# A change to a kernel

A Trainium2 kernel in raw Bass. Each change is traced through the code before it is run; then its result is given, and at the end why.

## The inputs

From the reference program:

~~~python
kernel_name = 'mk_vit_tower_d1_tok_img768_r4_74b2d3'
~~~

The reference program's inputs, by name, type and shape:

~~~text
x: float32 [128, 3, 128, 128]
L0_tok_conv_w: float32 [196, 3, 3, 3]
L0_tok_conv_b: float32 [196]
L0_tok_score_w: float32 [3]
L0_tok_embed_w: float32 [3, 192]
L0_tok_embed_b: float32 [192]
L0_attn_Wq: float32 [192, 256]
L0_attn_Wk: float32 [192, 256]
L0_attn_Wv: float32 [192, 256]
L0_attn_Wo: float32 [256, 192]
L0_attn_Wg: float32 [192, 192]
L0_ffn_router_w: float32 [8, 192]
L0_ffn_router_b: float32 [8]
L0_ffn_expert_w: float32 [8, 192, 192]
L0_ffn_expert_b: float32 [8, 192]
~~~

## The kernel

This version passes the check below. Parts that the changes do not touch are left out, as marked.

~~~python
from contextlib import ExitStack
from types import SimpleNamespace
import numpy as np
import concourse.bass as bass
from concourse import mybir
ALU = mybir.AluOpType
ACT = mybir.ActivationFunctionType
AX = mybir.AxisListType
RED = bass.bass_isa.ReduceOp
F32 = mybir.dt.float32
BF16 = mybir.dt.bfloat16
P = 128
H = W = 128
C = 3
S = 196
SC = S // 2
PW = W + 2
TAPS = 9
PLANES = 12
KROWS = TAPS * PLANES + 2
LOGIT_SCALE = 2.0 ** 64
ONES_PAIR = float(np.array([0x3F803F80], np.uint32).view(np.float32)[0])
NF = 13
NSUM = 5
CROWS = P
GROUPS = [2] * (W // 2 - 1) + [1, 1]
STARTS = [sum(GROUPS[:k]) for k in range(len(GROUPS))]
NG = len(GROUPS)
SLOTS = 5
RING = 13
assert NG % SLOTS == 0 and NG % RING == 0
SLICES = (10, 16, 23, 29, 36, 42, 49, 55)
PE_AT = dict(t3=0, t1=3, router=4, qk=(7, 12), total=7, scores=(17, 20, 23, 26), sums=(30, 31, 32, 33), t2=37,
             out=(41, 46), h=50, experts=[s + q for s in SLICES for q in range(4)], prep=(12, 22, 34))
ACT_AT = dict(xt=2, ct1=5, elu=(9, 14), router=9, scores=(19, 21, 24, 27), e=26, ct2=39, gate=(43, 48))
DVE_AT = dict(copy=5, router1=10, keep=13, elu=(15, 20), router2=16, pmax=17, negm=25, y=38, gated=(49, 54), h1=57,
              aggregate=59, x2=63, mix=[s + 8 + r for s in SLICES for r in range(2)], prep=(8, 16, 28, 40))
def constants():
    keep = np.ones((KROWS, 2), np.float32)
    q3 = np.array([(r % PLANES) >= 9 for r in range(TAPS * PLANES)] + [False, True])
    keep[:, 0] = ~q3
    keep[:, 1] = q3
    sel = np.zeros((P, NSUM), np.float32)
    for r in range(P):
        if r % 32 < 12:
            sel[r, (r % 32) % 4] = 1.0
        elif r % 32 == 12:
            sel[r, 4] = 1.0
    tri = np.triu(np.ones((SC, SC), np.float32))
    return keep, sel, np.eye(P, dtype=np.float32), tri
class Steps:
    def __init__(self, eng, sem, base=0):
        self.eng, self.sem, self.value = eng, sem, base
    def __call__(self, ins):
        ins.then_inc(self.sem, 1)
        self.value = self.value + 1
        self.eng.wait_ge(self.sem, self.value)
def need(eng, sem, value):
    if isinstance(value, int) and value <= 0:
        return
    eng.wait_ge(sem, value)
def image(i, par, shift):
    return i + (par + shift) // 2, (par + shift) % 2
def by_dve(k):
    return k % 12 == 5
def made(k):
    return by_dve(k), sum(1 for j in range(k + 1) if by_dve(j) == by_dve(k))
N_DVE = sum(1 for k in range(NG) if by_dve(k))
N_ACT = NG - N_DVE
assert not by_dve(NG - 1)
def segment_sums(nc, ctx, x, conv_w108, conv_b, score_w, keep_d, sel_d, pad_d, psum, tot):
    B = x.shape[0]
    x_v = x.rearrange("b c h w -> b h c w")
    def sb(name, shape, dt):
        return ctx.enter_context(nc.sbuf_tensor(name, shape, dt))
    def sem(name):
        return ctx.enter_context(nc.semaphore(name))
# ... lines 78 to 85 left out
    fs = sb("fs", [P, 2, 32, W], BF16)
    pmax = sb("pmax", [P, 2], F32)
    imax = sb("imax", [P, 2], F32)
    negm = sb("negm", [P, 2], F32)
    onehot = sb("onehot", [P, RING, 2, S], BF16)
    negmx = sb("negmx", [P, RING, 2], F32)
# ... lines 92 to 100 left out
    wB = sb("wB", [P, S], BF16)
    keep = sb("keep", [P, 2], F32)
    sel = sb("sel", [P, NSUM], F32)
    accs = sb("accs", [P, 2, S], F32)
# ... lines 105 to 109 left out
    ct = sb("ct", [SC, 2, 2, CROWS], F32)
    sums = sb("sums", [SC, 2, 2 * NSUM], F32)
    consts_in = sem("consts_in")
    borders_out = sem("borders_out")
# ... lines 114 to 137 left out
    tot_ready = sem("tot_ready")
    tot_copied = sem("tot_copied")
    x_v = x.rearrange("b c h w -> b h c w")
    pad_v = [pad_d[p, :, 0:(H + 2) * PW].rearrange("q (h w) -> h q w", w=PW)[1:H + 1] for p in range(2)]
    def sp_load_x(sp, n, par):
        need(sp, feats_ready, 2 * n + par - 1)
        sp.dma_start(xin[:, par], x_v[2 * n + par]).then_inc(x_in[par], 16)
    def sp_patches(sp, n, par):
        sp.wait_ge(split_done, 2 * n + par + 1)
        sp.dma_start(pad_v[par][:, 0:9, :], xs[:, par]).then_inc(planes_out[par], 16)
        sp.dma_start(pad_v[par][:, 9:12, :], xs[:, par, 0:3]).then_inc(planes_out[par], 16)
        sp.wait_ge(planes_out[par], n * 32 + 32)
        need(sp, image_done, 2 * n + par - 1)
        for j in range(TAPS):
            off = (j // 3) * PW + j % 3
            sp.dma_start(patches[j * PLANES:(j + 1) * PLANES, par], pad_d[par, :, off:off + H * PW]).then_inc(patches_in[par], 16)
    def sp_constants(sp):
        sp.dma_start(wrep[0:KROWS - 2], conv_w108).then_inc(consts_in, 16)
        for r in (KROWS - 2, KROWS - 1):
            sp.dma_start(wrep[r:r + 1], conv_b.rearrange("(a s) -> a s", a=1)).then_inc(consts_in, 16)
        sp.dma_start(keep[0:KROWS], keep_d).then_inc(consts_in, 16)
        sp.dma_start(sel[:, :], sel_d).then_inc(consts_in, 16)
        sp.dma_start(scw[:, :], score_w.rearrange("(a c) -> a c", a=1).to_broadcast([P, C])).then_inc(consts_in, 16)
        sp_load_x(sp, 0, 0)
        sp_load_x(sp, 0, 1)
    def sp_start(sp):
        sp.wait_ge(pool_init_done, 1)
        for p in range(2):
            for r in (0, H + 1):
                sp.dma_start(pad_d[p, :, r * PW:(r + 1) * PW], zrow[:, :]).then_inc(borders_out, 16)
            tail = pad_d.shape[2] - (H + 2) * PW
            sp.dma_start(pad_d[p, :, (H + 2) * PW:], zrow[:, 0:tail]).then_inc(borders_out, 16)
        sp.wait_ge(borders_out, 96)
        sp.wait_ge(ones_rows, 2)
        sp_patches(sp, 0, 0)
    POOL_STEPS = 9
    def zeros(m):
        return zero[:, 0:1].unsqueeze(2).to_broadcast([P, m, W])
    def pool_split(pool, n, par):
        b = 2 * n + par
        step = Steps(pool, pool_steps, b * POOL_STEPS)
        X = xin[:, par]
        x1, x2, x3 = (xs[:, par, 3 * q:3 * q + 3, 1:W + 1] for q in range(3))
# ... lines 181 to 189 left out
        pool.wait_ge(pmax_ready, b + 1)
        pool.tensor_tensor(x3, xres[:, :, :], x2, ALU.subtract).then_inc(split_done, 1)
        pool.partition_all_reduce(imax[:, par:par + 1], pmax[:, par:par + 1], P, RED.max).then_inc(imax_ready, 1)
    def pool_features(pool, n, par):
        b = 2 * n + par
        step = Steps(pool, pool_steps, b * POOL_STEPS + 5)
        X = xin[:, par]
        f1, f2, f3 = (fs[:, par, 4 * q:4 * q + 4] for q in range(3))
        pool.wait_ge(split_done, b + 1)
        pool.wait_ge(e_ready, b + 1)
        step(pool.tensor_tensor(feat[:, par, 1:4], X, feat[:, par, 0:1].to_broadcast([P, C, W]), ALU.mult))
        need(pool, image_done, b - 1)
        step(pool.tensor_tensor(f1, feat[:, par], zeros(4), ALU.add))
        step(pool.tensor_tensor(fres[:, :, :], feat[:, par], f1, ALU.subtract))
        step(pool.tensor_tensor(f2, fres[:, :, :], zeros(4), ALU.add))
        pool.tensor_tensor(f3, fres[:, :, :], f2, ALU.subtract).then_inc(feats_ready, 1)
        pool.wait_ge(feats_ready, b + 1)
    def pool_init(pool):
        pool.memset(zrow[:, :], 0.0).then_inc(pool_init_done, 1)
        pool.memset(zero[:, :], 0.0).then_inc(pool_init_done, 1)
        for p in range(2):
            pool.memset(xs[:, p], 0.0).then_inc(pool_init_done, 1)
            pool.memset(fs[:, p, 12:13], 1.0).then_inc(pool_init_done, 1)
            pool.memset(fs[:, p, 13:32], 0.0).then_inc(pool_init_done, 1)
        pool.wait_ge(pool_init_done, 8)
        pool.memset(patches[96:P, 1].bitcast(F32), ONES_PAIR).then_inc(ones_rows, 1)
        pool.wait_ge(ones_rows, 2)
        pool.wait_ge(consts_in, 96)
    LAG = SLOTS
    FIRST_SUMS = 2
    tap_rows = [patches[:, p].rearrange("q (h w) -> q h w", w=PW) for p in range(2)]
    def wait_hot(pe, b, k):
        dve_made, count = made(k)
        if dve_made:
            need(pe, hot_dve, b * N_DVE + count)
        else:
            need(pe, hot_act, b * N_ACT + count)
    def pe_logits(pe, b, par, k):
        if k >= SLOTS:
            wait_hot(pe, b, k - SLOTS)
        else:
            wait_hot(pe, b - 1, k - SLOTS + NG)
        for t in range(GROUPS[k]):
            w = STARTS[k] + t
            out = logits[k % SLOTS][:, t * S:(t + 1) * S]
            pe.matmul(out, tap_rows[par][:, :, w], wA[:, :], start=True, stop=False, skip_group_check=True)
            mm = pe.matmul(out, tap_rows[par][:, :, w], wB[:, :], start=False, stop=True, skip_group_check=True)
        mm.then_inc(logits_ready, 1)
    def pe_sums(pe, b, par, k):
        if k == 0:
            pe.wait_ge(feats_ready, b + 1)
            need(pe, acc_copied, b)
        wait_hot(pe, b, k)
        for t in range(GROUPS[k]):
            w = STARTS[k] + t
            q = w % 4
            mm = pe.matmul(acc[32 * q:32 * q + 32, 0:S], fs[:, par, :, w], onehot[:, k % RING, t],
                           start=(w < 4), stop=(w >= W - 4), skip_group_check=True)
        if k == NG - 1:
            mm.then_inc(image_done, 1)
    def pe_total(pe, b, par):
        pe.wait_ge(acc_copied, b + 1)
        for c in range(2):
            mm = pe.matmul(tot[0:SC, NSUM * c:NSUM * (c + 1)], accs[:, par, SC * c:SC * (c + 1)], sel[:, :],
                           start=True, stop=True)
        mm.then_inc(tot_ready, 1)
    def pe_group(pe, i, par, k, more):
        b = 2 * i + par
        if k + LAG < NG:
            pe_logits(pe, b, par, k + LAG)
        elif more:
            n1, par1 = image(i, par, 1)
            if k + LAG == NG:
                pe.wait_ge(patches_in[par1], n1 * (16 * TAPS) + 16 * TAPS)
            pe_logits(pe, b + 1, par1, k + LAG - NG)
        if k >= FIRST_SUMS:
            for j in range(0 if k == FIRST_SUMS else k, k + 1):
                pe_sums(pe, b, par, j)
    def pe_start(pe):
        pe.wait_ge(conv_w_ready, 1)
        pe.wait_ge(patches_in[0], 16 * TAPS)
        for k in range(LAG):
            pe_logits(pe, 0, 0, k)
    def dve_pmax(dve, b, par):
        dve.wait_ge(score_ready, b + 1)
        dve.tensor_reduce(pmax[:, par:par + 1], score[:, par], AX.X, ALU.max).then_inc(pmax_ready, 1)
    def dve_negm(dve, b, par):
        dve.wait_ge(imax_ready, b + 1)
        need(dve, enm_ready, b - 1)
        dve.tensor_scalar(negm[:, par:par + 1], imax[:, par:par + 1], -1.0, 0.0, ALU.mult, ALU.min).then_inc(negm_ready, 1)
    def dve_copy_acc(dve, b, par):
        dve.wait_ge(image_done, b + 1)
        dve.tensor_copy(accs[:, par], acc[:, 0:S]).then_inc(acc_copied, 1)
    def dve_keep(dve, b, par):
        dve.wait_ge(tot_ready, b + 1)
        need(dve, placed, b - 1)
        dve.tensor_copy(sums[:, par], tot[0:SC, 0:2 * NSUM]).then_inc(tot_copied, 1)
        need(dve, t2_done, b - 1)
        dve.tensor_scalar(ct[:, par, :, 35], tot[0:SC, 0:2 * NSUM].rearrange("p (c k) -> p c k", c=2)[:, :, 4], 0.0, None,
                          ALU.is_gt).then_inc(tot_copied, 1)
    def dve_group(dve, b, k):
        dve.wait_ge(logits_ready, b * NG + k + 1)
        m = GROUPS[k]
        src = logits[k % SLOTS][:, 0:m * S].rearrange("p (t s) -> p t s", t=m)
        dve.tensor_reduce(negmx[:, k % RING, 0:m], src, AX.X, ALU.max, negate=True).then_inc(max_ready, 1)
        if k and by_dve(k - 1):
            dve.wait_ge(max_ready, b * NG + k)
            m = GROUPS[k - 1]
            dve.scalar_tensor_tensor(
                out=onehot[:, (k - 1) % RING, 0:m], in0=logits[(k - 1) % SLOTS][:, 0:m * S].rearrange("p (t s) -> p t s", t=m),
                scalar=-1.0, in1=negmx[:, (k - 1) % RING, 0:m].unsqueeze(2).to_broadcast([P, m, S]),
                op0=ALU.mult, op1=ALU.is_equal).then_inc(hot_dve, 1)
    def dve_start(dve):
        steps = [0]
        def step(ins):
            ins.then_inc(dve_steps, 1)
            steps[0] += 1
            dve.wait_ge(dve_steps, steps[0])
# ... lines 308 to 310 left out
        K = KROWS
# ... lines 312 to 318 left out
        step(dve.scalar_tensor_tensor(out=wA[0:K], in0=w1[0:K], scalar=keep[0:K, 0:1], in1=w3k[0:K], op0=ALU.mult, op1=ALU.add))
        dve.tensor_scalar(wB[0:K], w2[0:K], keep[0:K, 0:1], None, ALU.mult).then_inc(conv_w_ready, 1)
        dve_pmax(dve, 0, 0)
        dve_negm(dve, 0, 0)
    def act_e(act, b, par):
        act.wait_ge(negm_ready, b + 1)
        need(act, placed, b - 1)
        act.activation(feat[:, par, 0], score[:, par], ACT.Exp, bias=negm[:, par:par + 1]).then_inc(e_ready, 1)
        act.activation(enm[:, par:par + 1], negm[0:SC, par:par + 1], ACT.Exp).then_inc(enm_ready, 1)
    def act_group(act, b, k):
        if by_dve(k):
            return
        act.wait_ge(max_ready, b * NG + k + 1)
        for t in range(GROUPS[k]):
            hot = act.activation(onehot[:, k % RING, t], logits[k % SLOTS][:, t * S:(t + 1) * S],
                                 ACT.Exp, bias=negmx[:, k % RING, t:t + 1])
        hot.then_inc(hot_act, 1)
    return dict(sp_constants=sp_constants, sp_start=sp_start, sp_load_x=sp_load_x, sp_patches=sp_patches,
                pool_init=pool_init, pool_split=pool_split, pool_features=pool_features,
                pe_start=pe_start, pe_group=pe_group, pe_total=pe_total,
                dve_start=dve_start, dve_pmax=dve_pmax, dve_negm=dve_negm, dve_copy_acc=dve_copy_acc, dve_keep=dve_keep,
                dve_group=dve_group, act_e=act_e, act_group=act_group,
                enm=enm, sums=sums, tot_copied=tot_copied, enm_ready=enm_ready, placed=placed,
                t2_done=t2_done, ct=ct)
DIM = 192
HEADS, HD = 4, 64
EXPERTS = 8
KC = DIM // 2
NTOK = H * W
LN_EPS = 1e-5
DEN_MIN = 1e-6
TOP_EPS = 1e-9
def layer(nc, ctx, B, wd, out_d, identity_d, tri_d, psum, seg):
    def sb(name, shape, dt=F32):
        return ctx.enter_context(nc.sbuf_tensor(name, shape, dt))
    def sem(name):
        return ctx.enter_context(nc.semaphore(name))
# ... lines 356 to 385 left out
    qk = sb("qk", [P, 2, 2 * S])
# ... lines 387 to 390 left out
    gated = sb("gated", [SC, 2, DIM])
    h1 = sb("h1", [SC, 2, 2, DIM])
# ... lines 393 to 396 left out
    x2 = sb("x2", [SC, 2, DIM])
# ... lines 398 to 415 left out
    sm = {n: sem(n) for n in names}
    for n in ("placed", "tot_copied", "t2_done"):
        sm[n] = seg[n]
    enm, sums = seg["enm"], seg["sums"]
    def wait(eng, name, value):
        if isinstance(value, int) and value <= 0:
            return
        eng.wait_ge(sm[name], value)
    G, F = psum[:, SLOTS + 1], psum[:, SLOTS + 2]
    def sp_weights(sp):
        n = [0]
        def load(dst, src):
            sp.dma_start(dst, src).then_inc(sm["weights_in"], 16)
            n[0] += 1
# ... lines 430 to 445 left out
    N_LOADS = 14
# ... lines 447 to 467 left out
    def pe_prep(pe, n):
        if n == 0:
            wait(pe, "weights_in", 16 * N_LOADS)
            wait(pe, "init_done", 12)
            wait(pe, "prep_copied", 1)
            for c in range(2):
                mm = pe.transpose(G[0:KC, 4 * c:4 * c + 4], ec[:, c * KC:(c + 1) * KC], ident[0:4, 0:4])
            mm.then_inc(sm["pe_prep"], 1)
        if n == 1:
            wait(pe, "prep_copied", 3)
            for c in range(2):
                pe.matmul(G[0:SC, 256:272], ones[0:KC, 0:SC], ecP[:, c], start=(c == 0), stop=(c == 1))
            for c in range(2):
                pe.matmul(F[0:4, 0:512], ecT[:, c], wqk[:, c], start=(c == 0), stop=(c == 1))
            for c in range(2):
                pe.matmul(G[0:4, 0:DIM], ecT[:, c], wg[:, c], start=(c == 0), stop=(c == 1))
            for h in range(HEADS):
                for c in range(2):
                    mm = pe.matmul(G[0:HD, 288 + 4 * h:292 + 4 * h], wv[:, c, h * HD:(h + 1) * HD], ecT[:, c],
                                   start=(c == 0), stop=(c == 1))
            mm.then_inc(sm["pe_prep"], 1)
        if n == 2:
            wait(pe, "prep_copied", 4)
            for h in range(HEADS):
                mm = pe.matmul(G[0:16, 0:DIM], avT[:, h], wo[:, h], start=(h == 0), stop=(h == HEADS - 1))
            mm.then_inc(sm["pe_prep"], 1)
    def dve_prep(dve, n):
        if n == 0:
# ... lines 496 to 498 left out
            st(dve.tensor_reduce(e4s[:, 0:1], e4[:, :], AX.X, ALU.add))
            st(dve.tensor_scalar(e4s[:, 1:2], e4s[:, 0:1], -1.0 / DIM, None, ALU.mult))
            dve.tensor_scalar(ec[:, :], e4[:, :], e4s[:, 1:2], None, ALU.add).then_inc(sm["prep_copied"], 1)
        if n == 1:
            wait(dve, "pe_prep", 1)
# ... lines 504 to 511 left out
        if n == 2:
            wait(dve, "pe_prep", 2)
            dve.tensor_copy(gram[:, :], G[0:SC, 256:272]).then_inc(sm["mats_ready"], 1)
            dve.tensor_copy(mqk[0:4, :], F[0:4, 0:512]).then_inc(sm["mats_ready"], 1)
            dve.tensor_copy(mout[0:4, DIM:2 * DIM], G[0:4, 0:DIM]).then_inc(sm["mats_ready"], 1)
            for h in range(HEADS):
                ins = dve.tensor_copy(avT[:, h, 4 * h:4 * h + 4], G[0:HD, 288 + 4 * h:292 + 4 * h])
            ins.then_inc(sm["prep_copied"], 1)
        if n == 3:
            wait(dve, "pe_prep", 3)
            dve.tensor_copy(mout[64:80, 0:DIM], G[0:16, 0:DIM]).then_inc(sm["mats_ready"], 1)
            dve.tensor_copy(mout[32:36, 2 * DIM:3 * DIM], e4[:, :]).then_inc(sm["mats_ready"], 1)
    Z_STEPS = 13
    def pool_z(pool, b, par):
        step = Steps(pool, sm["z_steps"], b * Z_STEPS)
        sv = sums[:, par].rearrange("p (c k) -> p c k", c=2)
        z, u = ct[:, par, :, 32:36], ct[:, par, :, 0:4]
        pool.wait_ge(seg["enm_ready"], b + 1)
        wait(pool, "tot_copied", 2 * b + 2)
        step(pool.tensor_tensor(den0[:, :], ntok[:, :], sv[:, :, 4], ALU.subtract))
        step(pool.tensor_tensor(den0[:, :], den0[:, :], enm[:, par:par + 1].to_broadcast([SC, 2]), ALU.mult))
        step(pool.tensor_tensor(den0[:, :], den0[:, :], sv[:, :, 0], ALU.add))
        step(pool.tensor_tensor(den0[:, :], den0[:, :], minus1[0:SC, :], ALU.pow))
        wait(pool, "t2_done", b - 1)
        step(pool.tensor_tensor(z[:, :, 0:3], sv[:, :, 1:4], den0[:, :].unsqueeze(2).to_broadcast([SC, 2, 3]), ALU.mult))
        for c in range(2):
            ins = pool.tensor_tensor(quad[:, c].rearrange("p (i j) -> p i j", i=4), z[:, c].unsqueeze(2).to_broadcast([SC, 4, 4]),
                                     z[:, c].unsqueeze(1).to_broadcast([SC, 4, 4]), ALU.mult)
        step(ins)
        step(pool.tensor_tensor(quad[:, :, :], quad[:, :, :], gram[:, :].unsqueeze(1).to_broadcast([SC, 2, 16]), ALU.mult))
        for m in (8, 4, 2):
            step(pool.tensor_tensor(quad[:, :, 0:m], quad[:, :, 0:m], quad[:, :, m:2 * m], ALU.add))
        step(pool.tensor_tensor(zvar[:, :], quad[:, :, 0], quad[:, :, 1], ALU.add))
        step(pool.tensor_tensor(zvar[:, :], zvar[:, :], eps[:, :], ALU.add))
        step(pool.tensor_tensor(zrstd[:, :], zvar[:, :], mhalf[:, :], ALU.pow))
        pool.tensor_tensor(u, z, zrstd[:, :].unsqueeze(2).to_broadcast([SC, 2, 4]), ALU.mult).then_inc(sm["placed"], 1)
    def pe_t1(pe, b, par):
        wait(pe, "placed", b + 1)
        wait(pe, "xt_ready", b)
        for c in range(2):
            mm = pe.transpose(G[0:CROWS, SC * c:SC * (c + 1)], ct[:, par, c], ident[0:SC, 0:SC])
        mm.then_inc(sm["t1_done"], 1)
    def act_ct1(act, b):
        wait(act, "t1_done", b + 1)
        act.copy(cT1[:, :], G[0:CROWS, 0:S]).then_inc(sm["ct1_ready"], 1)
    def pe_qk(pe, b, hp):
        wait(pe, "ct1_ready", b + 1)
        if hp == 1:
            wait(pe, "elu_ready", 2 * b + 1)
        for j in range(2):
            mm = pe.matmul(G[:, j * S:(j + 1) * S], mqk[:, 256 * j + 128 * hp:256 * j + 128 * (hp + 1)], cT1[:, :],
                           start=True, stop=True)
        mm.then_inc(sm["qk_done"], 1)
    def act_elu(act, b, hp):
        wait(act, "qk_done", 2 * b + hp + 1)
        act.activation(expx[:, hp], G[:, 0:2 * S], ACT.Exp, bias=minus1[:, 0:1]).then_inc(sm["er_ready"], 1)
    def dve_elu(dve, b, hp):
        wait(dve, "er_ready", 2 * b + hp + 1)
        dve.scalar_tensor_tensor(out=qk[:, hp], in0=G[:, 0:2 * S], scalar=1.0, in1=expx[:, hp],
                                 op0=ALU.max, op1=ALU.min).then_inc(sm["elu_ready"], 1)
    def pe_scores(pe, b, h):
        hp, r = h // 2, h % 2
        wait(pe, "elu_ready", 2 * b + 2)
        wait(pe, "at_copied", HEADS * b + h)
        rows = slice(HD * r, HD * (r + 1))
        q, k = qk[rows, hp, 0:S], qk[rows, hp, S:2 * S]
        pe.matmul(G[0:SC, 0:S], k[:, 0:SC], q, start=True, stop=True)
        pe.matmul(G[0:SC, S:S + SC], k[:, SC:S], q[:, SC:S], start=True, stop=True).then_inc(sm["at_done"], 1)
    def act_scores(act, b, h):
        wait(act, "at_done", HEADS * b + h + 1)
        act.copy(aT[:, h], G[0:SC, 0:3 * SC]).then_inc(sm["at_copied"], 1)
    def pool_mask(pool, b, h):
        wait(pool, "at_copied", HEADS * b + h + 1)
        v = aT[:, h].rearrange("p (g i) -> p g i", g=3)[:, 0:3:2]
        pool.tensor_tensor(v, v, tri[0:SC].unsqueeze(1).to_broadcast([SC, 2, SC]), ALU.mult).then_inc(sm["masked"], 1)
    def pe_sums2(pe, b, par, h):
        wait(pe, "masked", HEADS * (b + 1))
        o = [G[0:SC, 20 * c + 5 * h:20 * c + 5 * h + 5] for c in range(2)]
        pe.matmul(o[0], aT[:, h, 0:SC], ct[:, par, 0, 0:5], start=True, stop=True)
        pe.matmul(o[1], aT[:, h, SC:2 * SC], ct[:, par, 0, 0:5], start=True, stop=False)
        mm = pe.matmul(o[1], aT[:, h, 2 * SC:3 * SC], ct[:, par, 1, 0:5], start=False, stop=True)
        if h == HEADS - 1:
            mm.then_inc(sm["n_done"], 1)
    def dve_y(dve, b, par):
        wait(dve, "n_done", b + 1)
        st = Steps(dve, sm["y_steps"], 2 * b)
        num = G[0:SC, 0:40].rearrange("p (c h k) -> p c h k", c=2, h=HEADS)
        st(dve.tensor_scalar(den[:, :, :], num[:, :, :, 4], DEN_MIN, None, ALU.max))
        st(dve.reciprocal(rden[:, :, :], den[:, :, :]))
        out = ct[:, par, :, 64:80].rearrange("p c (h k) -> p c h k", h=HEADS)
        dve.tensor_tensor(out, num[:, :, :, 0:4], rden[:, :, :].unsqueeze(3).to_broadcast([SC, 2, HEADS, 4]),
                          ALU.mult).then_inc(sm["y_ready"], 1)
    def pe_t2(pe, b, par):
        wait(pe, "y_ready", b + 1)
        for c in range(2):
            mm = pe.transpose(G[0:CROWS, SC * c:SC * (c + 1)], ct[:, par, c], ident[0:SC, 0:SC])
        mm.then_inc(sm["t2_done"], 1)
    def act_ct2(act, b):
        wait(act, "t2_done", b + 1)
        act.copy(cT2[:, :], G[0:CROWS, 0:S]).then_inc(sm["ct2_ready"], 1)
    def pe_h(pe, b):
        wait(pe, "gated_ready", 2 * b + 2)
        for c in range(2):
            mm = pe.matmul(G[0:SC, DIM * c:DIM * (c + 1)], cT2[:, SC * c:SC * (c + 1)], mout[:, 2 * DIM:3 * DIM],
                           start=True, stop=True)
        mm.then_inc(sm["h_done"], 1)
    def pe_out(pe, b, c):
        wait(pe, "ct2_ready", b + 1)
        if c == 1:
            wait(pe, "gated_ready", 2 * b + 1)
        pe.matmul(G[0:SC, 0:2 * DIM], cT2[:, SC * c:SC * (c + 1)], mout[:, 0:2 * DIM],
                  start=True, stop=True).then_inc(sm["o_done"], 1)
    def act_gate(act, b, c):
        wait(act, "o_done", 2 * b + c + 1)
        act.activation(th[:, c], G[0:SC, DIM:2 * DIM], ACT.Tanh, scale=0.5).then_inc(sm["th_ready"], 1)
    def dve_gated(dve, b, c):
        wait(dve, "th_ready", 2 * b + c + 1)
        dve.scalar_tensor_tensor(out=gated[:, c], in0=th[:, c], scalar=1.0, in1=G[0:SC, 0:DIM],
                                 op0=ALU.add, op1=ALU.mult).then_inc(sm["gated_ready"], 1)
    def dve_h1(dve, b, par):
        wait(dve, "gated_ready", 2 * b + 2)
        wait(dve, "h_done", b + 1)
        dve.scalar_tensor_tensor(out=h1[:, par], in0=gated[:, :, :], scalar=0.5,
                                 in1=G[0:SC, 0:2 * DIM].rearrange("p (c d) -> p c d", c=2),
                                 op0=ALU.mult, op1=ALU.add).then_inc(sm["h1_ready"], 1)
        wait(dve, "h1_ready", b + 1)
        for c in range(2):
            dve.bn_stats(bns[:, c], h1[:, par, c]).then_inc(sm["var_steps"], 1)
        wait(dve, "var_steps", 2 * b + 2)
    def dve_aggregate(dve, b):
        for c in range(2):
            ins = dve.bn_aggr(mv[:, c], bns[:, c])
        ins.then_inc(sm["var_ready"], 1)
    def pool_rstd(pool, b):
        wait(pool, "var_ready", b + 1)
        pool.tensor_tensor(vare[:, :], mv[:, :, 1], eps[:, :], ALU.add).then_inc(sm["rstd_steps"], 1)
        wait(pool, "rstd_steps", b + 1)
        pool.tensor_tensor(rstd[:, :], vare[:, :], mhalf[:, :], ALU.pow).then_inc(sm["rstd_ready"], 1)
    def dve_x2(dve, b, par):
        wait(dve, "rstd_ready", b + 1)
        for c in range(2):
            ins = dve.tensor_scalar(x2[:, c], h1[:, par, c], mv[:, c, 0:1], rstd[:, c:c + 1], ALU.subtract, ALU.mult)
        ins.then_inc(sm["x2_ready"], 1)
    def pe_t3(pe, b):
        wait(pe, "x2_ready", b + 1)
        for kc in range(2):
            for c in range(2):
                mm = pe.transpose(G[0:KC, S * kc + SC * c:S * kc + SC * (c + 1)], x2[:, c, KC * kc:KC * (kc + 1)],
                                  ident[0:SC, 0:SC])
        mm.then_inc(sm["t3_done"], 1)
    def act_xt(act, b, par):
        wait(act, "t3_done", b + 1)
        wait(act, "ff_done", 8 * (b - 1))
        act.copy(xT[0:KC, par].rearrange("p k s -> p (k s)"), G[0:KC, 0:2 * S]).then_inc(sm["xt_ready"], 1)
    def rows_of(t, par, kc, c):
        return t[:, par, kc, SC * c:SC * (c + 1)]
    def pe_router(pe, b, par):
        wait(pe, "xt_ready", b + 1)
        wait(pe, "mixed", 16 * b)
        for c in range(2):
            for kc in range(2):
                mm = pe.matmul(F[0:SC, EXPERTS * c:EXPERTS * (c + 1)], rows_of(xT, par, kc, c), wrt[:, kc],
                               start=(kc == 0), stop=(kc == 1))
        mm.then_inc(sm["r_done"], 1)
    def dve_router1(dve, b):
        wait(dve, "r_done", b + 1)
        dve.tensor_copy(rs[:, :, 0:EXPERTS], F[0:SC, 0:2 * EXPERTS].rearrange("p (c e) -> p c e", c=2)).then_inc(sm["r_steps"], 1)
        for c in range(2):
            ins = dve.max(rs[:, c, 8:16], F[0:SC, EXPERTS * c:EXPERTS * (c + 1)])
        ins.then_inc(sm["r_steps"], 1)
        wait(dve, "r_steps", b * N_RSTEPS + 2)
        dve.tensor_tensor(rd[:, :, :], rs[:, :, 0:10], rs[:, :, 8:9].to_broadcast([SC, 2, 10]), ALU.subtract)\
           .then_inc(sm["rd_ready"], 1)
    def act_router(act, b):
        wait(act, "rd_ready", b + 1)
        act.activation(re[:, :, :], rd[:, :, :], ACT.Exp).then_inc(sm["re_ready"], 1)
    N_RSTEPS = 5
    def dve_router2(dve, b, par):
        wait(dve, "re_ready", b + 1)
        st = Steps(dve, sm["r_steps"], b * N_RSTEPS + 2)
        dve.tensor_reduce(rsum[:, :], re[:, :, 0:EXPERTS], AX.X, ALU.add)
        dve.tensor_tensor(rmask[:, :, :], rd[:, :, 0:EXPERTS], rd[:, :, 9:10].to_broadcast([SC, 2, EXPERTS]), ALU.is_ge)
        st(dve.tensor_tensor(rtop[:, :], re[:, :, 8], re[:, :, 9], ALU.add))
        dve.tensor_tensor(rw[:, :, :], rmask[:, :, :], re[:, :, 0:EXPERTS], ALU.mult)
        st(dve.scalar_tensor_tensor(out=rnorm[:, :], in0=rsum[:, :], scalar=TOP_EPS, in1=rtop[:, :], op0=ALU.mult, op1=ALU.add))
        st(dve.reciprocal(rinv[:, :], rnorm[:, :]))
        dve.tensor_tensor(wt[:, par], rw[:, :, :], rinv[:, :].unsqueeze(2).to_broadcast([SC, 2, EXPERTS]), ALU.mult)\
           .then_inc(sm["w_ready"], 1)
    def pe_experts(pe, b, par, n, q, kept):
        c, pair = n // 4, n % 4
        r, kc = q // 2, q % 2
        if q == 0:
            wait(pe, "mixed", 16 * b + 2 * n)
            if n == 0:
                wait(pe, "rd_ready", b + 1)
                wait(pe, "tot_copied", 2 * kept)
        e = 2 * pair + r
        mm = pe.matmul(F[0:SC, DIM * r:DIM * (r + 1)], rows_of(xT, par, kc, c), wff[:, kc, DIM * e:DIM * (e + 1)],
                       start=(kc == 0), stop=(kc == 1))
        if q == 3:
            mm.then_inc(sm["ff_done"], 1)
    def dve_mix(dve, b, par, n, r):
        c, pair = n // 4, n % 4
        wait(dve, "ff_done", 8 * b + n + 1)
        if n == 0 and r == 0:
            wait(dve, "w_ready", b + 1)
            wait(dve, "out_ready", 2 * b - 2)
        e, mix = 2 * pair + r, (mixa, mixb)[r]
        y, w = F[0:SC, DIM * r:DIM * (r + 1)], wt[:, par, c, e:e + 1]
        if pair:
            wait(dve, "mixed", 16 * b + 2 * n - 1 + r)
        if pair == 0 and r == 1:
            ins = dve.tensor_scalar(mix[:, par, c], y, w, None, ALU.mult)
        else:
            ins = dve.scalar_tensor_tensor(out=mix[:, par, c], in0=y, scalar=w, in1=(mix if pair else h1)[:, par, c],
                                           op0=ALU.mult, op1=ALU.add)
        ins.then_inc(sm["mixed"], 1)
    def pool_out(pool, b, par, c):
        wait(pool, "mixed", 16 * b + 8 * (c + 1))
        wait(pool, f"stored{par}", 8 * (b - par))
        pool.tensor_tensor(outb[:, par, c], mixa[:, par, c], mixb[:, par, c], ALU.add).then_inc(sm["out_ready"], 1)
    def sp_store(sp, b, par):
        wait(sp, "out_ready", 2 * b + 2)
        sp.dma_start(out_d[b].rearrange("(c p) d -> p c d", c=2), outb[:, par]).then_inc(sm[f"stored{par}"], 16)
    def sp_stored(sp):
        for par in range(2):
            wait(sp, f"stored{par}", 8 * B)
    return dict(sp_weights=sp_weights, sp_store=sp_store, sp_stored=sp_stored, pool_init=pool_init, pool_z=pool_z,
                pool_mask=pool_mask, pool_rstd=pool_rstd, pool_out=pool_out,
                pe_prep=pe_prep, pe_t1=pe_t1, pe_qk=pe_qk, pe_scores=pe_scores, pe_sums2=pe_sums2, pe_t2=pe_t2,
                pe_h=pe_h, pe_out=pe_out, pe_t3=pe_t3, pe_router=pe_router, pe_experts=pe_experts,
                act_ct1=act_ct1, act_elu=act_elu, act_scores=act_scores, act_ct2=act_ct2, act_gate=act_gate,
                act_xt=act_xt, act_router=act_router,
                dve_prep=dve_prep, dve_elu=dve_elu, dve_y=dve_y, dve_gated=dve_gated, dve_h1=dve_h1,
                dve_aggregate=dve_aggregate, dve_x2=dve_x2, dve_router1=dve_router1, dve_router2=dve_router2,
                dve_mix=dve_mix, mats_ready=sm["mats_ready"], rd_ready=sm["rd_ready"])
def build(nc, a, out_d, n_images):
    B = n_images
    with ExitStack() as ctx:
        psum = ctx.enter_context(nc.psum_tensor("psum", [P, 8, 512], F32))[:, :, :]
        pad_d = nc.dram_tensor("planes_pad", [2, PLANES, (H + 2) * PW + 60], BF16).ap()
        g = SimpleNamespace(**segment_sums(nc, ctx, a["x"], a["conv_w108"], a["conv_b"], a["score_w"], a["keep"], a["sel"],
                                           pad_d, psum, psum[:, SLOTS + 2]))
        t = SimpleNamespace(**layer(nc, ctx, B, a, out_d, a["ident"], a["tri"], psum, vars(g)))
        block = ctx.enter_context(nc.Block())
        def rounds(eng, one_round):
            def at(r):
                one_round(eng, r // 2, r % 2, r, [0 <= r - j < B for j in range(4)], r + 1 < B, r + 2 < B)
            head = min(6, B)
            for r in range(head):
                at(r)
            if B - 2 > head:
                with eng.Fori(head // 2, B // 2 - 1) as i:
                    for par in range(2):
                        one_round(eng, i, par, None, [True] * 4, True, True)
            for r in range(max(head, B - 2), B + 3):
                at(r)
        def sp_round(sp, i, par, r, does, more, more2):
            if more:
                g.sp_patches(sp, *image(i, par, 1))
            if more2:
                g.sp_load_x(sp, i + 1, par)
            if does[3]:
                t.sp_store(sp, 2 * i + par - 3, 1 - par)
        def pool_round(pool, i, par, r, does, more, more2):
            b = 2 * i + par
            if more:
                g.pool_split(pool, *image(i, par, 1))
            if r == 1:
                pool.wait_ge(t.mats_ready, 5)
            if does[1]:
                t.pool_z(pool, b - 1, 1 - par)
            if does[2]:
                for h in range(HEADS):
                    t.pool_mask(pool, b - 2, h)
            if more:
                g.pool_features(pool, *image(i, par, 1))
            if does[3]:
                t.pool_out(pool, b - 3, 1 - par, 0)
            if does[2]:
                t.pool_rstd(pool, b - 2)
            if does[3]:
                t.pool_out(pool, b - 3, 1 - par, 1)
        def pe_round(pe, i, par, r, does, more, more2):
            b = 2 * i + par
            kept = b if r is None else min(r, B)
            if r == 2:
                pe.wait_ge(t.mats_ready, 5)
            for k in range(NG):
                if does[0]:
                    g.pe_group(pe, i, par, k, more)
                if r == 0 and k in PE_AT["prep"]:
                    t.pe_prep(pe, PE_AT["prep"].index(k))
                if does[3]:
                    if k == PE_AT["t3"]:
                        t.pe_t3(pe, b - 3)
                    if k == PE_AT["router"]:
                        t.pe_router(pe, b - 3, 1 - par)
                if does[1] and k == PE_AT["total"]:
                    need(pe, t.rd_ready, b - 2)
                    g.pe_total(pe, b - 1, 1 - par)
                if does[2]:
                    if k == PE_AT["t1"]:
                        t.pe_t1(pe, b - 2, par)
                    if k in PE_AT["qk"]:
                        t.pe_qk(pe, b - 2, PE_AT["qk"].index(k))
                    if k in PE_AT["scores"]:
                        t.pe_scores(pe, b - 2, PE_AT["scores"].index(k))
                    if k in PE_AT["sums"]:
                        t.pe_sums2(pe, b - 2, par, PE_AT["sums"].index(k))
                    if k == PE_AT["t2"]:
                        t.pe_t2(pe, b - 2, par)
                    if k == PE_AT["h"]:
                        t.pe_h(pe, b - 2)
                    if k in PE_AT["out"]:
                        t.pe_out(pe, b - 2, PE_AT["out"].index(k))
                if does[3] and k in PE_AT["experts"]:
                    at = PE_AT["experts"].index(k)
                    t.pe_experts(pe, b - 3, 1 - par, at // 4, at % 4, kept)
        def act_round(act, i, par, r, does, more, more2):
            b = 2 * i + par
            for k in range(NG):
                if does[0]:
                    g.act_group(act, b, k)
                if more and k == ACT_AT["e"]:
                    g.act_e(act, b + 1, 1 - par)
                if does[2]:
                    if k == ACT_AT["ct1"]:
                        t.act_ct1(act, b - 2)
                    if k in ACT_AT["elu"]:
                        t.act_elu(act, b - 2, ACT_AT["elu"].index(k))
                    if k in ACT_AT["scores"]:
                        t.act_scores(act, b - 2, ACT_AT["scores"].index(k))
                    if k == ACT_AT["ct2"]:
                        t.act_ct2(act, b - 2)
                    if k in ACT_AT["gate"]:
                        t.act_gate(act, b - 2, ACT_AT["gate"].index(k))
                if does[3] and k == ACT_AT["xt"]:
                    t.act_xt(act, b - 3, 1 - par)
                if does[3] and k == ACT_AT["router"]:
                    t.act_router(act, b - 3)
        def dve_round(dve, i, par, r, does, more, more2):
            b = 2 * i + par
            for k in range(NG):
                if does[0]:
                    g.dve_group(dve, b, k)
                if r == 0 and k in DVE_AT["prep"]:
                    t.dve_prep(dve, DVE_AT["prep"].index(k))
                if does[1] and k == DVE_AT["copy"]:
                    g.dve_copy_acc(dve, b - 1, 1 - par)
                if does[1] and k == DVE_AT["keep"]:
                    g.dve_keep(dve, b - 1, 1 - par)
                if more and k == DVE_AT["pmax"]:
                    g.dve_pmax(dve, b + 1, 1 - par)
                if more and k == DVE_AT["negm"]:
                    g.dve_negm(dve, b + 1, 1 - par)
                if does[3] and k == DVE_AT["router1"]:
                    t.dve_router1(dve, b - 3)
                if does[3] and k == DVE_AT["router2"]:
                    t.dve_router2(dve, b - 3, 1 - par)
                if does[3] and k in DVE_AT["mix"]:
                    at = DVE_AT["mix"].index(k)
                    t.dve_mix(dve, b - 3, 1 - par, at // 2, at % 2)
                if does[2]:
                    if k in DVE_AT["elu"]:
                        t.dve_elu(dve, b - 2, DVE_AT["elu"].index(k))
                    if k == DVE_AT["y"]:
                        t.dve_y(dve, b - 2, par)
                    if k in DVE_AT["gated"]:
                        t.dve_gated(dve, b - 2, DVE_AT["gated"].index(k))
                    if k == DVE_AT["h1"]:
                        t.dve_h1(dve, b - 2, par)
                    if k == DVE_AT["aggregate"]:
                        t.dve_aggregate(dve, b - 2)
                    if k == DVE_AT["x2"]:
                        t.dve_x2(dve, b - 2, par)
        @block.sync
        def _(sp):
            g.sp_constants(sp)
            g.sp_start(sp)
            t.sp_weights(sp)
            rounds(sp, sp_round)
            t.sp_stored(sp)
        @block.gpsimd
        def _(pool):
            g.pool_init(pool)
            g.pool_split(pool, 0, 0)
            t.pool_init(pool)
            g.pool_features(pool, 0, 0)
            rounds(pool, pool_round)
        @block.tensor
        def _(pe):
            g.pe_start(pe)
            rounds(pe, pe_round)
        @block.scalar
        def _(act):
            act.preload_act_table(ACT.Exp)
            g.act_e(act, 0, 0)
            rounds(act, act_round)
        @block.vector
        def _(dve):
            g.dve_start(dve)
            rounds(dve, dve_round)
def kernel(**inputs):
# ... lines 916 to 923 left out
    aps = {n: nc.dram_tensor(f"in_{n}", v.shape, _mybir.dt.from_np(v.dtype), kind="ExternalInput").ap()
           for n, v in arrays.items()}
    out_d = nc.dram_tensor("out", (n_images, S, DIM), _mybir.dt.float32, kind="ExternalOutput").ap()
# ... lines 927 to 929 left out
def layout(given):
    keep, sel, ident, tri = constants()
    w = given["L0_tok_conv_w"].transpose(2, 3, 1, 0).reshape(TAPS, 1, C, S)
    arrays = {
# ... lines 934 to 944 left out
        "expert_b": given["L0_ffn_expert_b"],
        "keep": keep, "sel": sel, "ident": ident, "tri": tri,
    }
    return {n: np.ascontiguousarray(v) for n, v in arrays.items()}
~~~

## The check

Each version is built for the chip and then run in the instruction-level simulator with its race detector on. The run must end, and the outputs must be finite and agree with the reference within bounds. A version can fail by a data race, a semaphore race, a deadlock, NaN or inf, wrong values, a read of memory that it has not written, or a refusal by the build. The simulator fills memory that was never written with NaN and refuses most reads of bytes that still belong to an earlier tile.

## Change 1, to the kernel above

~~~diff
--- before.py
+++ after.py
@@ -29,12 +29,12 @@
 SLOTS = 5
 RING = 13
 assert NG % SLOTS == 0 and NG % RING == 0
-SLICES = (10, 16, 23, 29, 36, 42, 49, 55)
-PE_AT = dict(t3=0, t1=3, router=4, qk=(7, 12), total=7, scores=(17, 20, 23, 26), sums=(30, 31, 32, 33), t2=37,
-             out=(41, 46), h=50, experts=[s + q for s in SLICES for q in range(4)], prep=(12, 22, 34))
-ACT_AT = dict(xt=2, ct1=5, elu=(9, 14), router=9, scores=(19, 21, 24, 27), e=26, ct2=39, gate=(43, 48))
-DVE_AT = dict(copy=5, router1=10, keep=13, elu=(15, 20), router2=16, pmax=17, negm=25, y=38, gated=(49, 54), h1=57,
-              aggregate=59, x2=63, mix=[s + 8 + r for s in SLICES for r in range(2)], prep=(8, 16, 28, 40))
+SLICES = (12, 18, 25, 31, 38, 44, 50, 56)
+PE_AT = dict(t2=0, t3=3, total=3, t1=6, router=8, qk=(11, 16), out=(22, 27), h=31, scores=(34, 38, 42, 46),
+             sums=(53, 54, 55, 56), experts=[s + q for s in SLICES for q in range(4)], prep=(12, 22, 34))
+ACT_AT = dict(ct2=2, xt=5, ct1=8, router=12, elu=(14, 19), gate=(24, 29), e=26, scores=(37, 41, 45, 49))
+DVE_AT = dict(copy=5, keep=9, router1=13, router2=17, pmax=18, elu=(20, 25), negm=26, gated=(30, 35), h1=38,
+              aggregate=41, x2=47, y=63, mix=[s + 7 + r for s in SLICES for r in range(2)], prep=(8, 16, 28, 40))
 def constants():
     keep = np.ones((KROWS, 2), np.float32)
     q3 = np.array([(r % PLANES) >= 9 for r in range(TAPS * PLANES)] + [False, True])
@@ -547,7 +547,7 @@
         pool.tensor_tensor(u, z, zrstd[:, :].unsqueeze(2).to_broadcast([SC, 2, 4]), ALU.mult).then_inc(sm["placed"], 1)
     def pe_t1(pe, b, par):
         wait(pe, "placed", b + 1)
-        wait(pe, "xt_ready", b)
+        wait(pe, "xt_ready", b - 1)
         for c in range(2):
             mm = pe.transpose(G[0:CROWS, SC * c:SC * (c + 1)], ct[:, par, c], ident[0:SC, 0:SC])
         mm.then_inc(sm["t1_done"], 1)
@@ -572,7 +572,10 @@
     def pe_scores(pe, b, h):
         hp, r = h // 2, h % 2
         wait(pe, "elu_ready", 2 * b + 2)
-        wait(pe, "at_copied", HEADS * b + h)
+        if h == 0:
+            wait(pe, "h1_ready", b)
+        else:
+            wait(pe, "at_copied", HEADS * b + h)
         rows = slice(HD * r, HD * (r + 1))
         q, k = qk[rows, hp, 0:S], qk[rows, hp, S:2 * S]
         pe.matmul(G[0:SC, 0:S], k[:, 0:SC], q, start=True, stop=True)
@@ -617,7 +620,9 @@
         mm.then_inc(sm["h_done"], 1)
     def pe_out(pe, b, c):
         wait(pe, "ct2_ready", b + 1)
-        if c == 1:
+        if c == 0:
+            wait(pe, "elu_ready", min(2 * b + 4, 2 * B) if isinstance(b, int) else 2 * b + 4)
+        else:
             wait(pe, "gated_ready", 2 * b + 1)
         pe.matmul(G[0:SC, 0:2 * DIM], cT2[:, SC * c:SC * (c + 1)], mout[:, 0:2 * DIM],
                   start=True, stop=True).then_inc(sm["o_done"], 1)
@@ -654,6 +659,7 @@
         ins.then_inc(sm["x2_ready"], 1)
     def pe_t3(pe, b):
         wait(pe, "x2_ready", b + 1)
+        wait(pe, "ct2_ready", min(b + 2, B) if isinstance(b, int) else b + 2)
         for kc in range(2):
             for c in range(2):
                 mm = pe.transpose(G[0:KC, S * kc + SC * c:S * kc + SC * (c + 1)], x2[:, c, KC * kc:KC * (kc + 1)],
@@ -665,9 +671,10 @@
         act.copy(xT[0:KC, par].rearrange("p k s -> p (k s)"), G[0:KC, 0:2 * S]).then_inc(sm["xt_ready"], 1)
     def rows_of(t, par, kc, c):
         return t[:, par, kc, SC * c:SC * (c + 1)]
-    def pe_router(pe, b, par):
+    def pe_router(pe, b, par, kept):
         wait(pe, "xt_ready", b + 1)
         wait(pe, "mixed", 16 * b)
+        wait(pe, "tot_copied", 2 * kept)
         for c in range(2):
             for kc in range(2):
                 mm = pe.matmul(F[0:SC, EXPERTS * c:EXPERTS * (c + 1)], rows_of(xT, par, kc, c), wrt[:, kc],
@@ -697,14 +704,13 @@
         st(dve.reciprocal(rinv[:, :], rnorm[:, :]))
         dve.tensor_tensor(wt[:, par], rw[:, :, :], rinv[:, :].unsqueeze(2).to_broadcast([SC, 2, EXPERTS]), ALU.mult)\
            .then_inc(sm["w_ready"], 1)
-    def pe_experts(pe, b, par, n, q, kept):
+    def pe_experts(pe, b, par, n, q):
         c, pair = n // 4, n % 4
         r, kc = q // 2, q % 2
         if q == 0:
             wait(pe, "mixed", 16 * b + 2 * n)
             if n == 0:
                 wait(pe, "rd_ready", b + 1)
-                wait(pe, "tot_copied", 2 * kept)
         e = 2 * pair + r
         mm = pe.matmul(F[0:SC, DIM * r:DIM * (r + 1)], rows_of(xT, par, kc, c), wff[:, kc, DIM * e:DIM * (e + 1)],
                        start=(kc == 0), stop=(kc == 1))
@@ -744,7 +750,7 @@
                 act_xt=act_xt, act_router=act_router,
                 dve_prep=dve_prep, dve_elu=dve_elu, dve_y=dve_y, dve_gated=dve_gated, dve_h1=dve_h1,
                 dve_aggregate=dve_aggregate, dve_x2=dve_x2, dve_router1=dve_router1, dve_router2=dve_router2,
-                dve_mix=dve_mix, mats_ready=sm["mats_ready"], rd_ready=sm["rd_ready"])
+                dve_mix=dve_mix, mats_ready=sm["mats_ready"], mixed=sm["mixed"])
 def build(nc, a, out_d, n_images):
     B = n_images
     with ExitStack() as ctx:
@@ -756,23 +762,23 @@
         block = ctx.enter_context(nc.Block())
         def rounds(eng, one_round):
             def at(r):
-                one_round(eng, r // 2, r % 2, r, [0 <= r - j < B for j in range(4)], r + 1 < B, r + 2 < B)
+                one_round(eng, r // 2, r % 2, r, [0 <= r - j < B for j in range(5)], r + 1 < B, r + 2 < B)
             head = min(6, B)
             for r in range(head):
                 at(r)
             if B - 2 > head:
                 with eng.Fori(head // 2, B // 2 - 1) as i:
                     for par in range(2):
-                        one_round(eng, i, par, None, [True] * 4, True, True)
-            for r in range(max(head, B - 2), B + 3):
+                        one_round(eng, i, par, None, [True] * 5, True, True)
+            for r in range(max(head, B - 2), B + 4):
                 at(r)
         def sp_round(sp, i, par, r, does, more, more2):
             if more:
                 g.sp_patches(sp, *image(i, par, 1))
             if more2:
                 g.sp_load_x(sp, i + 1, par)
-            if does[3]:
-                t.sp_store(sp, 2 * i + par - 3, 1 - par)
+            if does[4]:
+                t.sp_store(sp, 2 * i + par - 4, par)
         def pool_round(pool, i, par, r, does, more, more2):
             b = 2 * i + par
             if more:
@@ -781,17 +787,17 @@
                 pool.wait_ge(t.mats_ready, 5)
             if does[1]:
                 t.pool_z(pool, b - 1, 1 - par)
+            if more:
+                g.pool_features(pool, *image(i, par, 1))
+            if does[4]:
+                t.pool_out(pool, b - 4, par, 0)
+            if does[3]:
+                t.pool_rstd(pool, b - 3)
             if does[2]:
                 for h in range(HEADS):
                     t.pool_mask(pool, b - 2, h)
-            if more:
-                g.pool_features(pool, *image(i, par, 1))
-            if does[3]:
-                t.pool_out(pool, b - 3, 1 - par, 0)
-            if does[2]:
-                t.pool_rstd(pool, b - 2)
-            if does[3]:
-                t.pool_out(pool, b - 3, 1 - par, 1)
+            if does[4]:
+                t.pool_out(pool, b - 4, par, 1)
         def pe_round(pe, i, par, r, does, more, more2):
             b = 2 * i + par
             kept = b if r is None else min(r, B)
@@ -802,14 +808,20 @@
                     g.pe_group(pe, i, par, k, more)
                 if r == 0 and k in PE_AT["prep"]:
                     t.pe_prep(pe, PE_AT["prep"].index(k))
+                if does[3] and k == PE_AT["t2"]:
+                    t.pe_t2(pe, b - 3, 1 - par)
+                if does[4] and k == PE_AT["t3"]:
+                    t.pe_t3(pe, b - 4)
+                if does[1] and k == PE_AT["total"]:
+                    need(pe, t.mixed, 16 * (b - 4))
+                    g.pe_total(pe, b - 1, 1 - par)
+                if does[4] and k == PE_AT["router"]:
+                    t.pe_router(pe, b - 4, par, kept)
                 if does[3]:
-                    if k == PE_AT["t3"]:
-                        t.pe_t3(pe, b - 3)
-                    if k == PE_AT["router"]:
-                        t.pe_router(pe, b - 3, 1 - par)
-                if does[1] and k == PE_AT["total"]:
-                    need(pe, t.rd_ready, b - 2)
-                    g.pe_total(pe, b - 1, 1 - par)
+                    if k in PE_AT["out"]:
+                        t.pe_out(pe, b - 3, PE_AT["out"].index(k))
+                    if k == PE_AT["h"]:
+                        t.pe_h(pe, b - 3)
                 if does[2]:
                     if k == PE_AT["t1"]:
                         t.pe_t1(pe, b - 2, par)
@@ -819,15 +831,9 @@
                         t.pe_scores(pe, b - 2, PE_AT["scores"].index(k))
                     if k in PE_AT["sums"]:
                         t.pe_sums2(pe, b - 2, par, PE_AT["sums"].index(k))
-                    if k == PE_AT["t2"]:
-                        t.pe_t2(pe, b - 2, par)
-                    if k == PE_AT["h"]:
-                        t.pe_h(pe, b - 2)
-                    if k in PE_AT["out"]:
-                        t.pe_out(pe, b - 2, PE_AT["out"].index(k))
-                if does[3] and k in PE_AT["experts"]:
+                if does[4] and k in PE_AT["experts"]:
                     at = PE_AT["experts"].index(k)
-                    t.pe_experts(pe, b - 3, 1 - par, at // 4, at % 4, kept)
+                    t.pe_experts(pe, b - 4, par, at // 4, at % 4)
         def act_round(act, i, par, r, does, more, more2):
             b = 2 * i + par
             for k in range(NG):
@@ -842,14 +848,16 @@
                         t.act_elu(act, b - 2, ACT_AT["elu"].index(k))
                     if k in ACT_AT["scores"]:
                         t.act_scores(act, b - 2, ACT_AT["scores"].index(k))
+                if does[3]:
                     if k == ACT_AT["ct2"]:
-                        t.act_ct2(act, b - 2)
+                        t.act_ct2(act, b - 3)
                     if k in ACT_AT["gate"]:
-                        t.act_gate(act, b - 2, ACT_AT["gate"].index(k))
-                if does[3] and k == ACT_AT["xt"]:
-                    t.act_xt(act, b - 3, 1 - par)
-                if does[3] and k == ACT_AT["router"]:
-                    t.act_router(act, b - 3)
+                        t.act_gate(act, b - 3, ACT_AT["gate"].index(k))
+                if does[4]:
+                    if k == ACT_AT["xt"]:
+                        t.act_xt(act, b - 4, par)
+                    if k == ACT_AT["router"]:
+                        t.act_router(act, b - 4)
         def dve_round(dve, i, par, r, does, more, more2):
             b = 2 * i + par
             for k in range(NG):
@@ -865,26 +873,27 @@
                     g.dve_pmax(dve, b + 1, 1 - par)
                 if more and k == DVE_AT["negm"]:
                     g.dve_negm(dve, b + 1, 1 - par)
-                if does[3] and k == DVE_AT["router1"]:
-                    t.dve_router1(dve, b - 3)
-                if does[3] and k == DVE_AT["router2"]:
-                    t.dve_router2(dve, b - 3, 1 - par)
-                if does[3] and k in DVE_AT["mix"]:
-                    at = DVE_AT["mix"].index(k)
-                    t.dve_mix(dve, b - 3, 1 - par, at // 2, at % 2)
+                if does[4] and k == DVE_AT["router1"]:
+                    t.dve_router1(dve, b - 4)
+                if does[4] and k == DVE_AT["router2"]:
+                    t.dve_router2(dve, b - 4, par)
                 if does[2]:
                     if k in DVE_AT["elu"]:
                         t.dve_elu(dve, b - 2, DVE_AT["elu"].index(k))
                     if k == DVE_AT["y"]:
                         t.dve_y(dve, b - 2, par)
+                if does[3]:
                     if k in DVE_AT["gated"]:
-                        t.dve_gated(dve, b - 2, DVE_AT["gated"].index(k))
+                        t.dve_gated(dve, b - 3, DVE_AT["gated"].index(k))
                     if k == DVE_AT["h1"]:
-                        t.dve_h1(dve, b - 2, par)
+                        t.dve_h1(dve, b - 3, 1 - par)
                     if k == DVE_AT["aggregate"]:
-                        t.dve_aggregate(dve, b - 2)
+                        t.dve_aggregate(dve, b - 3)
                     if k == DVE_AT["x2"]:
-                        t.dve_x2(dve, b - 2, par)
+                        t.dve_x2(dve, b - 3, 1 - par)
+                if does[4] and k in DVE_AT["mix"]:
+                    at = DVE_AT["mix"].index(k)
+                    t.dve_mix(dve, b - 4, par, at // 2, at % 2)
         @block.sync
         def _(sp):
             g.sp_constants(sp)
~~~

### Trace

1. The diff in order, effect only.
 - Schedule tables: `NG` = 65 is unchanged, and the mix offset goes from +8 to +7.
 - `pe_t1` (bank G): the `xt_ready` wait drops from b to b-1.
 - `pe_scores` h=0 (G): waits `h1_ready` b in place of `at_copied`.
 - `pe_out` c=0 (G): adds `elu_ready`.
 - `pe_t3` (G): adds `ct2_ready`.
 - `pe_router` (bank F) takes `kept` and the `tot_copied` wait; `pe_experts` loses both.
 - The export becomes `mixed`, and `does` has 5 entries with rounds to B+3.
 - SP stores image b-4. Pool runs z, features, out0, rstd, masks, out1.
 - PE, ACT and DVE: t2/out/h and gated/h1/x2 run on b-3, t3/router/experts/mix on b-4. Total waits `mixed`. Mix runs last within a k.

2. Bank G in a middle round b. PE order: t2(b-3) k0, t3(b-4) k3, t1(b-2) k6, qk(b-2) k11/16, out(b-3) k22/27, h(b-3) k31, scores(b-2) k34..46, sums(b-2) k53..56. Each writer needs the previous reader gone.
 - t2: `y_ready` b-2 covers DVE's read of the sums.
 - t3: `ct2_ready` (b-4)+2 = b-2 is image b-3's copy.
 - t1: `xt_ready` (b-2)-1 = b-3 is image b-4's copy.
 - qk0: `ct1_ready`; qk1: the first `elu_ready`.
 - out0: `elu_ready` 2(b-3)+4 = 2(b-1), both halves of image b-2; DVE's elu follows ACT's by `er_ready`.
 - out1 and h: `gated_ready`, which follows `th_ready`.
 - scores0: `h1_ready` b-2 is image b-3. Its old `at_copied` wait is implied by the earlier sums wait on `masked`.
 - sums: `masked` 4(b-1) implies all four copies.

3. First rounds of G. At r=3, t2(0) is read by `act_ct2`, there is no t3, and t1(1) has `xt_ready` 0, so no wait. Can t1(1) overwrite G under ACT's read? Before t1 at k=6, `pe_group` calls `pe_logits` for 11, which waits `wait_hot(3, 6)`: `hot_act` ≥ 3*N_ACT+6. ACT issues that increment at its k=6, after ct2 at k=2. The Trainium skill's PSUM page states ScalarE is strict FIFO and that engine-attached updates fire on completion. `act_group` already relies on this, its first activation being covered by the second's increment. This holds when `does[0]` is true at r=3, so for B ≥ 4; the code that sets B is left out, but the loop with a head of 6 is written for larger B. At r=4, t3(0) waits `ct2_ready` 2 and t1(2) waits `xt_ready` 1.

4. Last rounds of G. At r=B+2 there is no t1 or qk: t2(B-1), t3(B-2), then out(B-1, 0) with `elu_ready` min(2B+2, 2B) = 2B. Is ACT's read of t3(B-2) finished? `pe_router(B-2)` at k=8 waits `xt_ready` B-1 on the same queue, before k=22. At r=B+3, t3(B-1) waits min(B+1, B) = B, reachable, and `x2_ready` B follows h1's read of G.

5. Bank F. Total(b-1) at k=3 waits `mixed` 16(b-4), which is every mix through image b-5, the last F reader. Router(b-4) at k=8 waits `tot_copied` 2b, and `dve_keep(b-1)` increments to 2b. Experts(b-4) follow with `rd_ready`, after DVE's F reads. At r=B+1 and later, `kept` = B gives 2B, reachable. Prep at r=0 reads F on DVE before the `acc_copied` 1 that total(0) waits for.

6. SBUF reuse.
 - `ct[par]`: keep(b-1) and z(b-1) overwrite image b-3's half, each waiting `t2_done` b-2, which is t2(b-3) at k=0 of this round.
 - `h1[1-par]` is written in round b and read by mix in round b+1; its next write comes in b+2, behind DVE's own later `mixed` waits.
 - `x2` is single: x2(b-3) at k=47 follows `rstd_ready`, `var_ready`, `h_done`, hence PE past t3(b-4).
 - `cT2`: ct2 waits `t2_done`, after out/h of the previous image on PE.
 - `qk`/`expx`: rewritten after `qk_done`, which follows the previous scores in PE order. PE matmuls complete in program order.
 - `aT`: rewritten after `at_done`, behind the previous sums.
 - `xT[par]`: `ff_done` 8(b-5), past image b-6. `mixa[par]`: `out_ready` 2(b-4)-2, past image b-6. `outb`: `stored{par}` 8(b'-par), with the parity of b-4 equal to par.
 - `th`, `rd`, `re`, `mv`, `rstd`: single, each rewritten behind a chain through its reader.

7. Deadlock. PE at k has issued logits k+5, so it may wait for DVE up to k+5. PE3 needs DVE5 (copy). PE8 needs 9, PE12 needs 13, PE16 needs 20 (elu). PE22 needs 25, PE27 needs 30, PE31 needs 35, PE34 needs 38 (h1). Experts at 18, 25, 31, 38, 44, 50, 56 need DVE 20, 26, 33, 39, 46, 52, 58. All lie within 5.

8. Does DVE reach 38 while PE is stuck at scores0? Expert n=3's last matmul is at PE k=34, after scores in the same k, and mix n=3 is at DVE k=38. The changed DVE code runs h1 before mix within k=38, so h1 does not depend on `ff_done` n=3. The same ordering puts elu before mix at k=20 and 25. Mix n=2 at 32/33 needs PE28, before h at 31.

9. Pool. Features waits `e_ready` (ACT 26, negm at DVE 26), and nothing earlier in PE/DVE needs masks or rstd. out0 waits `mixed` +8 (DVE 39), rstd waits DVE 41, and x2 at DVE 47 waits rstd. Masks need ACT 37..49, and PE53 needs the masks. out1 needs DVE 64, and only later work depends on it. `act_e(b+1)` waits `placed` b, from z(b-1), which precedes features. SP's store(b-4) follows out1 and then patches(b+2), needed at PE k=60 of the next round. No cycle appears.

10. Names and loop. `t.mixed` is exported, `rd_ready` is no longer used through `t`, and signatures match calls. The loop starts at round 6, where all five `does` hold, and ends at B-3, so unclamped register values stay reachable. Parities match the images: b-4 is par, b-3 is 1-par. The wait counts that the change touches have one incrementing engine each. `dve_prep`, `pool_init` and others are partly left out and unchanged.

11. Weighing: no uncovered reader, cycle or wrong index was found. The riskiest access is t1(1) writing G at r=3, closed by `wait_hot(pe, b, k - SLOTS)` behind ACT's ct2; next is scores0 over h, closed by `wait(pe, "h1_ready", b)`. The forecast is a pass.

Verdict before the run: it passes the check (chance of passing: 88 in 100).

### Result

The version passed the check.

## Why change 1 passed

A near version failed with a data race:

~~~text
PsumBankConflict: PSUM bank conflict (core 0): PE WRITE(psum) and the earlier DVE READ(psum) both use PSUM bank 7, partitions 0-31, and nothing orders them: the earlier instruction is DVE instruction #14770 and engine PE is only synchronized with DVE instructions through #14768.
[cut]
~~~

From that version to this one:

~~~diff
--- before.py
+++ after.py
@@ -674,4 +674,5 @@
     def pe_router(pe, b, par, kept):
         wait(pe, "xt_ready", b + 1)
+        wait(pe, "mixed", 16 * b)
         wait(pe, "tot_copied", 2 * kept)
         for c in range(2):
~~~

Bank 7 is `F`, since `F = psum[:, SLOTS + 2]`. It could most easily have broken in the drain rounds. Through round B, `need(pe, t.mixed, 16 * (b - 4))` before `pe_total` already makes PE wait for every mix through image b-5. That wait sits under `does[1]`, which is false from round B+1, while `pe_router` still runs there for images B-3 to B-1. `tot_copied` at 2B is reached by `dve_keep` at k=9 of round B, before that round's last mixes at k=63 and 64. The previous image's last expert wait is only 16b'+14, so two DVE reads of `F` stay uncovered.

The line `wait(pe, "mixed", 16 * b)` in `pe_router` asks for all 16 mixes of each earlier image and closes this. The near version lacks only that line. Its message names a PE write and a DVE read of bank 7, with PE synchronized through #14768 and the reader #14770. That fits 14 of 16 mixes covered. The pair is likely `pe_router` for image B-3 against the mix n=7, r=1 of image B-4, as the message names no function.

The deciding rule is that two engines on one bank and quadrant must be ordered. It comes from the message and from the Trainium skill's PSUM page.

On a chip. No chip run of this version is shown, and a pass in the simulator leaves that open.

The trace in hindsight. The forecast was right. Step 5 decided bank F but is incomplete: it closes router(b-4) with total's `mixed` 16(b-4) and `tot_copied`. For `r=B+1 and later` it checks only that 2B is reachable. There total is absent, and the needed value at r=B+1 is `mixed` 16(B-3), held only by the router's own wait, which the step never quotes. Steps 2 to 4 on bank G, step 6 on buffer reuse and steps 7 to 9 on progress recount correctly. The pass settles them for the simulator run only. Step 3's condition B ≥ 4 and step 10's unchanged initialisation rested on left-out lines.

To carry over. When a change moves pipeline stages by a round, recheck each shared PSUM bank in the drain rounds. A wait inside a conditional stage vanishes there, so each remaining writer needs a wait, its own or an earlier one on its queue, covering the bank's last reader.
